# A change to a kernel

A Trainium2 kernel in raw Bass. Each change is traced through the code before it is run; then its result is given, and at the end why.

## The inputs

From the reference program:

~~~python
kernel_name = 'mk_seq_postln_d1_jaxref_r8_e687d2'
_drawn_inputs = setup_inputs
def setup_inputs(seed: int=0):
    np.random.seed(seed)
    _w = jnp.asarray
    def _L0_attn_setup():
        import jax, jax.numpy as jnp
        import numpy as np
        DIM = 128
        HEADS = 16
        HEAD_DIM = DIM // HEADS
        FEAT = 32
        B, N = (4, 512)
        def _elu1(x):
            return jnp.where(x > 0, x + 1.0, jnp.exp(x))
        key = jax.random.key(seed)
        k_x, k_qkv, k_proj, k_wo, k_bo = jax.random.split(key, 5)
        x = jax.random.normal(k_x, (B, N, DIM), dtype=jnp.float32)
        w_qkv = jax.random.normal(k_qkv, (DIM, 3 * DIM), dtype=jnp.float32) * (1.0 / np.sqrt(DIM))
        proj_matrix = jax.random.normal(k_proj, (HEADS, HEAD_DIM, FEAT), dtype=jnp.float32) * (1.0 / np.sqrt(HEAD_DIM))
        w_out = jax.random.normal(k_wo, (DIM, DIM), dtype=jnp.float32) * (1.0 / np.sqrt(DIM))
        b_out = jax.random.normal(k_bo, (DIM,), dtype=jnp.float32) * 0.01
        return {'x': x, 'w_qkv': w_qkv, 'proj_matrix': proj_matrix, 'w_out': w_out, 'b_out': b_out}
    _L0_attn_in = _L0_attn_setup()
    def _L0_ffn_setup():
        import jax, jax.numpy as jnp
        import numpy as np
        B, S, H, F, E = (4, 256, 128, 512, 8)
        key = jax.random.key(seed)
        ks = jax.random.split(key, 8)
        s = 1.0 / np.sqrt(H)
        sf = 1.0 / np.sqrt(F)
        return {'x': jax.random.normal(ks[0], (B, S, H), jnp.float32), 'wr': jax.random.uniform(ks[1], (H, E), jnp.float32, -s, s), 'br': jax.random.uniform(ks[2], (E,), jnp.float32, -s, s), 'w1': jax.random.uniform(ks[3], (E, H, F), jnp.float32, -s, s), 'b1': jax.random.uniform(ks[4], (E, F), jnp.float32, -s, s), 'w2': jax.random.uniform(ks[5], (E, F, H), jnp.float32, -sf, sf), 'b2': jax.random.uniform(ks[6], (E, H), jnp.float32, -sf, sf)}
    _L0_ffn_in = _L0_ffn_setup()
    _d = {'L0_attn_x': _L0_attn_in['x'], 'L0_attn_w_qkv': _L0_attn_in['w_qkv'], 'L0_attn_proj_matrix': _L0_attn_in['proj_matrix'], 'L0_attn_w_out': _L0_attn_in['w_out'], 'L0_attn_b_out': _L0_attn_in['b_out'], 'L0_ffn_wr': _L0_ffn_in['wr'], 'L0_ffn_br': _L0_ffn_in['br'], 'L0_ffn_w1': _L0_ffn_in['w1'], 'L0_ffn_b1': _L0_ffn_in['b1'], 'L0_ffn_w2': _L0_ffn_in['w2'], 'L0_ffn_b2': _L0_ffn_in['b2']}
    _x0 = _d['L0_attn_x']
    _d['L0_attn_x'] = jax.random.normal(jax.random.fold_in(jax.random.key(seed), 1), (4, 1024, 128), dtype=_x0.dtype)
    del _x0
    return _d
def setup_inputs(seed=0):
    import zlib
    import numpy as np
    out = dict(_drawn_inputs(seed))
    spreads = {}
    factors = {'L0_ffn_b1': 3.144}
    for name, (base, spread) in spreads.items():
        noise = np.random.default_rng([zlib.crc32(name.encode()), seed]).standard_normal(out[name].shape)
        drawn = base * np.exp(spread * noise) if base else spread * noise
        out[name] = jnp.asarray(drawn.astype(out[name].dtype))
    for name, factor in factors.items():
        out[name] = (out[name] * factor).astype(out[name].dtype)
    return out
~~~

## The kernel

This version passes the check below. Parts that the changes do not touch are left out, as marked.

~~~python
from contextlib import ExitStack
import concourse.bass as bass
from concourse import mybir
F32 = mybir.dt.float32
F32R = mybir.dt.float32r
BF16 = mybir.dt.bfloat16
I32 = mybir.dt.int32
U32 = mybir.dt.uint32
ALU = mybir.AluOpType
ACT = mybir.ActivationFunctionType
AX = mybir.AxisListType
ENG = mybir.EngineType
P = 128
LN_EPS = 1e-5
DEN_EPS = 1e-8
def build(nc, x, w_qkv, proj, w_out, b_out, wr, br, w1, b1, w2, b2, out):
    B, N, D = x.shape
    H, HD, F = proj.shape
    E, _, FF = w1.shape
    T = B * N // P
    TB = N // P
    GT = 4
    G = T // GT
    NF = H * F
    C = NF // P
    HC = H // C
    CD = HC * HD
    FC = FF // P
    NT = T + E - 1
    CAP = B * N + P
    RW = D + 4
    NO_TOKEN = 1 << 20
# ... lines 33 to 36 left out
    sorted_rows = nc.dram_tensor("sorted_rows", [E * CAP, RW], F32, kind="Internal").ap()
    ctx = ExitStack()
    with ctx:
        def sb(name, shape, dt=F32):
            return ctx.enter_context(nc.sbuf_tensor(name, shape, dt))
        def sem(name):
            return ctx.enter_context(nc.semaphore(name))
        pair = [ctx.enter_context(nc.psum_tensor(f"pair{i}", [P, 1024], F32)) for i in range(3)]
        bank = [pair[i // 2][:, (i % 2) * 512:(i % 2 + 1) * 512] for i in range(6)]
        bank += [ctx.enter_context(nc.psum_tensor(f"bank{i}", [P, 512], F32)) for i in range(6, 8)]
        ident = sb("ident", [P, P])
        before = sb("before", [P, P], BF16)
# ... lines 49 to 61 left out
        block_mask = sb("block_mask", [P, 2 * D])
        ones_kv = sb("ones_kv", [P, CD])
        den_eps = sb("den_eps", [P, 1])
# ... lines 65 to 71 left out
        WB = 6
        w1_slot = sb("w1_slot", [P, WB, FF])
        WX = FF + D + FC
# ... lines 75 to 83 left out
        KB = 4
        kfeat = sb("kfeat", [P, KB, NF])
        VB = 2 * GT
        vals = sb("vals", [P, VB, D + E])
        x_score = sb("x_score", [P, T, E])
        kvT = sb("kvT", [P, 2 * D])
        kv_diag = sb("kv_diag", [P, B * 2 * D])
        QB = 3
        XR = 4
        qexp = sb("qexp", [P, QB, 512])
        qfeat = sb("qfeat", [P, 2, C, 512])
        den_inv = sb("den_inv", [P, 2, 512])
        newton = sb("newton", [P, 512])
        attnT = sb("attnT", [P, 2, GT * P])
        res = sb("res", [P, 2, GT, D])
        stats = sb("stats", [P, GT, 6])
        mean_var = sb("mean_var", [P, 2, GT, 2])
        var_eps = sb("var_eps", [P, 2, GT])
        rstd = sb("rstd", [P, 2, GT])
        shift = sb("shift", [P, 2, GT])
        x1 = sb("x1", [P, XR, GT, RW])
        mid_score = sb("mid_score", [P, 2, GT, E])
# ... lines 106 to 120 left out
        kept = sb("kept", [1, E - 1])
        base = sb("base", [1, 1])
        tiles_end = sb("tiles_end", [1, E + 1])
        jump = sb("jump", [1, E - 1])
# ... lines 125 to 133 left out
        PR = 8
        PC = 3
        NPF = E * CAP // (P * PR * PC)
        assert NPF * P * PR * PC == E * CAP
        pad_rows = sb("pad_rows", [P, PR, RW])
        XS = 12
        NY = 4
        xs = sb("xs", [P, XS, RW])
        RB = 4
        NP = (NT + 1) // 2
# ... lines 144 to 157 left out
        zeroed = sem("zeroed")
# ... lines 159 to 188 left out
        xb_done = sem("xb_done")
        q_pre = sem("q_pre")
        q_exp = sem("q_exp")
        q_done = sem("q_done")
        attn_pre = sem("attn_pre")
        log_ready = sem("log_ready")
        inv_ready = sem("inv_ready")
        newton_ready = sem("newton_ready")
        rden_ready = sem("rden_ready")
        attnT_ready = sem("attnT_ready")
        out_pre = sem("out_pre")
        res_ready = sem("res_ready")
        stats_ready = sem("stats_ready")
        mv_ready = sem("mv_ready")
        ve_ready = sem("ve_ready")
        rstd_ready = sem("rstd_ready")
        shift_ready = sem("shift_ready")
        number_ready = sem("number_ready")
        x1_ready = sem("x1_ready")
# ... lines 208 to 235 left out
        TAB_A, TAB_B = 14, 16
        def reach(eng, s, count):
            if not isinstance(count, int) or count > 0:
                eng.wait_ge(s, count)
        def offset(eng, kind, table, t, most):
            if t == 0:
                eng.wait_ge(tab_step, TAB_A)
            if t == NA:
                eng.wait_ge(tab_step, TAB_A + TAB_B)
            return nc.values_load(table[0:1, t:t + 1], engines=(kind,), min_val=0, max_val=most,
                                  skip_runtime_bounds_check_because="made on the chip from counts that add up")
        def product(out, weights, moving, spans, start=True):
            for w, m in ((0, 0), (0, 1), (1, 0)):
                for to, of in spans:
                    last = nc.tensor.matmul(out[:, to], weights[:, w, :], moving[:, m, of], start=(start and w + m == 0), stop=(w == 1))
            return last
        HALF = NF // 2
        UT, UB = T // 2, TB // 2
# ... lines 254 to 258 left out
        def kvT_pair(b):
            return ((b + 1) * TB + 4) % 3 if b < B - 1 else 2
# ... lines 261 to 263 left out
        num_bank, den_bank = bank[3], bank[6]
# ... lines 265 to 267 left out
        GA = 5
        NA = -((E * (P - 1) - GA * GT * P) // P)
        FIRST_PART = 2
        PARTS = 5
# ... lines 272 to 274 left out
        def _(sp):
            sp.dma_start(wqkv_sb[:, :], w_qkv).then_inc(const_in, 16)
            sp.dma_start(proj_sb[:, :], proj.rearrange("h d f -> (h d) f")).then_inc(const_in, 16)
            def load_x(g):
                sp.dma_start(x_all[:, g * GT:(g + 1) * GT, :], x_groups[g]).then_inc(x_loaded[g], 16)
# ... lines 280 to 290 left out
            def prefill(n):
                sp.dma_start(empty_rows[n], pad_rows[:, :, :].rearrange("p r w -> p (r w)").unsqueeze(1).to_broadcast([P, PC, PR * RW])
                             ).then_inc(prefilled, 16)
# ... lines 294 to 301 left out
            def load_rows(t):
                reach(sp, xs_turned, t - XS + 1)
                if t >= XS:
                    sp.wait_ge(stored[t % NY], 16 * ((t - XS) // NY + 1))
                at = offset(sp, ENG.SP, row_tab, t, E * CAP - P)
                sp.dma_start(xs[:, t % XS, :], sorted_rows[bass.ds(at, P), :]).then_inc(xs_loaded[t % XS], 16)
                reach(sp, hid_pre, t - WB + 1)
                at = offset(sp, ENG.SP, e_tab, t, (E - 1) * FF)
                sp.dma_start(w1_slot[:, t % WB, :], w1_pieces[bass.ds(at, FF), :].rearrange("(p c) d -> p (c d)", c=FC)
                             ).then_inc(w1_loaded[t % WB], 16)
            for i in range(XR):
# ... lines 313 to 320 left out
        def _(pool):
            g_ = nc.gpsimd
            g_.memset(ident[:, :], 1.0).then_inc(zeroed, 1)
            g_.memset(before[:, :], 1.0).then_inc(zeroed, 1)
            g_.memset(head_mask[:, :], 1.0).then_inc(zeroed, 1)
            g_.memset(ones_bf[:, :], 1.0)
            g_.memset(ones_kv[:, :], 1.0)
            g_.memset(mean_of[:, :], 1.0 / D)
            g_.memset(den_eps[:, :], DEN_EPS)
            g_.memset(zero[:, :], 0.0)
            g_.memset(minus_one[:, :], -1.0)
            g_.memset(share[:, :], 1.0 / P)
            g_.memset(block_mask[:, :], 1.0).then_inc(zeroed, 1)
            g_.memset(onehot[:, :, :], 0.0)
            g_.memset(minus_half[:, :], -0.5)
            g_.memset(x1[:, :, :, :], 0.0).then_inc(zeroed, 1)
            g_.memset(pad_rows[:, :, :], 0.0).then_inc(zeroed, 1)
            g_.memset(ones_e[:, :], 1.0)
            g_.memset(tiles_end[:, :], 0.0)
            pool.wait_ge(zeroed, 6)
            g_.affine_select(out=ident[:, :], in_=ident[:, :], compare_op=ALU.is_equal, fill=0.0, base=0,
                             pattern=[[-1, P]], channel_multiplier=1)
            g_.affine_select(out=before[:, :], in_=before[:, :], compare_op=ALU.is_gt, fill=0.0, base=0,
                             pattern=[[1, P]], channel_multiplier=-1)
            g_.affine_select(out=head_mask[:, :], in_=head_mask[:, :], compare_op=ALU.is_ge, fill=0.0, base=0,
                             pattern=[[-HD, H]], channel_multiplier=1).then_inc(zeroed, 1)
            g_.affine_select(out=block_mask[:, :], in_=block_mask[:, :], compare_op=ALU.is_ge, fill=0.0, base=0,
                             pattern=[[0, 2 * C], [-F, HC], [0, HD]], channel_multiplier=1).then_inc(zeroed, 1)
            pool.wait_ge(zeroed, 8)
            g_.affine_select(out=head_mask[:, :], in_=head_mask[:, :], compare_op=ALU.is_ge, fill=0.0, base=HD - 1,
                             pattern=[[HD, H]], channel_multiplier=-1)
            g_.affine_select(out=block_mask[:, :], in_=block_mask[:, :], compare_op=ALU.is_ge, fill=0.0, base=F - 1,
                             pattern=[[0, 2 * C], [F, HC], [0, HD]], channel_multiplier=-1)
            g_.iota(expert_no[:, :], pattern=[[1, E]], base=0, channel_multiplier=0, allow_small_or_imprecise_dtypes=True)
            g_.iota(region[:, :], pattern=[[CAP, E]], base=0, channel_multiplier=0, allow_small_or_imprecise_dtypes=True)
            g_.iota(next_row[:, :], pattern=[[CAP, E]], base=0, channel_multiplier=0, allow_small_or_imprecise_dtypes=True)
            g_.iota(tile_no[:, :], pattern=[[1, NT]], base=0, channel_multiplier=0, allow_small_or_imprecise_dtypes=True)
            g_.iota(region_up[:, :], pattern=[[CAP, E]], base=1 - P, channel_multiplier=0, allow_small_or_imprecise_dtypes=True)
            g_.iota(pad_rows[:, :, D:D + 1].bitcast(I32), pattern=[[0, PR], [0, 1]], base=NO_TOKEN, channel_multiplier=0).then_inc(pool_consts, 1)
            def residual_base(g):
                tiles = slice(g * GT, (g + 1) * GT)
                if g == 0:
                    pool.wait_ge(const_in, 16 * 7)
                pool.wait_ge(x_turned, (g + 1) * GT)
                g_.tensor_tensor(x_all[:, tiles, :], x_all[:, tiles, :],
                                 bout_sb[:, :].unsqueeze(1).to_broadcast([P, GT, D]), ALU.add).then_inc(xb_done, 1)
                at = g * GT % VB
                pool.wait_ge(v_ready, (g + 1) * GT)
                pool.wait_ge(wout_ready, 2)
                g_.tensor_tensor(x_score[:, tiles, :], vals[:, at:at + GT, D:D + E],
                                 bout_score[:, :].unsqueeze(1).to_broadcast([P, GT, E]), ALU.add).then_inc(xw_ready, 1)
            def inverse_deviation(g):
                par = g % 2
                pool.wait_ge(ve_ready, g + 1)
                reach(pool, x1_ready, g - 1)
                g_.tensor_tensor(rstd[:, par, :], var_eps[:, par, :], minus_half[:, :], ALU.pow).then_inc(rstd_ready, 1)
            def token_numbers(g):
                ring = g % XR
                if g >= XR:
                    pool.wait_ge(scattered[ring], 16 * GT * (g // XR))
                g_.iota(x1[:, ring, :, D:D + 1].bitcast(I32), pattern=[[P, GT], [0, 1]], base=g * GT * P,
                        channel_multiplier=1).then_inc(number_ready, 1)
            def scatter(g, tiles):
                ring = g % XR
                pool.wait_ge(dest_ready, g + 1)
                pool.wait_ge(x1_ready, g + 1)
                pool.wait_ge(number_ready, g + 1)
                if g == 0:
                    pool.wait_ge(prefilled, 16 * NPF)
                for i in tiles:
                    g_.indirect_dma_start(out=sorted_rows, out_offset=bass.IndirectOffsetOnAxis(ap=dest[:, ring, i:i + 1], axis=0),
                                          in_=x1[:, ring, i, :], in_offset=None).then_inc(scattered[ring], 16)
            def group_step(s):
                if 0 <= s - 2 < G:
                    token_numbers(s - 2)
                    inverse_deviation(s - 2)
                if 0 <= s - 3 < G:
                    scatter(s - 3, range(GT))
            last_token = pool.to_reg(B * N - 1)
            def inverse_deviations(j):
                n = min(2, NT - 2 * j)
                pool.wait_ge(ve3_ready, j + 1)
                reach(pool, y_ready, 2 * (j - 1))
                g_.tensor_tensor(rstd3[:, j % 2, 0:n], ve3[:, j % 2, 0:n], minus_half[:, 0:n], ALU.pow).then_inc(rstd3_ready, 1)
            def store(t):
                pool.wait_ge(y_ready, t + 1)
                g_.indirect_dma_start(out=out_rows, out_offset=bass.IndirectOffsetOnAxis(ap=xs[:, t % XS, D:D + 1].bitcast(I32), axis=0),
                                      in_=y[:, t % NY, :], in_offset=None, bounds_check=last_token,
                                      oob_is_err=False).then_inc(stored[t % NY], 16)
            def tile_step(s):
                if s == NT - 1:
                    inverse_deviations(s // 2)
                if 0 <= s - 2 < NT:
                    store(s - 2)
                if s % 2 == 1 and 0 <= s < NT - 1:
                    inverse_deviations(s // 2)
# ... lines 417 to 433 left out
            for i in range(NY):
                pool.wait_ge(stored[i], 16 * len(range(i, NT, NY)))
        @block.tensor
        def _(pe):
# ... lines 438 to 440 left out
            for i in range(2):
                nc.tensor.transpose(bank[0][:, i * P:(i + 1) * P], wqkv_sb[:, i * D:(i + 1) * D], ident[:, :]).then_inc(w_turned, 1)
            mm(bank[3][:, 0:E], mean_of[:, :], wr_sb[:, :], start=True, stop=True).then_inc(wr_mean, 1)
            nc.tensor.transpose(bank[4][:, 0:P], wout_sb[:, 0:D], ident[:, :]).then_inc(wout_turned, 1)
            pe.wait_ge(b1_in, 16)
# ... lines 446 to 448 left out
            for i in (1, 0):
                mm(bank[1 + i][:, :], wT[:, i, :], proj_diag[:, :, :].rearrange("p h f -> p (h f)"),
                   start=True, stop=True).then_inc(w_feat_pre, 1)
            pe.wait_ge(woutT_ready, 1)
            pe.wait_ge(wr_mid_ready, 1)
            mm(bank[5][:, 0:E], woutT[:, :], wr_mid[:, :], start=True, stop=True)
            mm(bank[5][:, E:2 * E], bout_col[:, :].to_broadcast([P, P]), wr_mid[:, :], start=True, stop=True).then_inc(wout_pre, 1)
            def turn_pair(u):
                pe.wait_ge(x_loaded[2 * u // GT], 16)
                reach(pe, xT_low, u)
                for t in (2 * u, 2 * u + 1):
                    nc.tensor.transpose(xT_bank[:, t % 2 * P:(t % 2 + 1) * P], x_all[:, t, :], ident[:, :]).then_inc(x_turned, 1)
# ... lines 461 to 473 left out
            def add_kv(t):
# ... lines 475 to 479 left out
                for a in range(2):
                    for k in range(C):
                        heads = slice(k * CD, (k + 1) * CD)
                        last = mm(kv_bank[heads, a * P:(a + 1) * P], ones_kv[:, :] if a else vals[:, t % VB, heads],
                                  kfeat[:, t % KB, k * P:(k + 1) * P],
                                  start=(t % TB == 0 and a == 0), stop=(t % TB == TB - 1), skip_group_check=True)
                last.then_inc(kv_added, 1)
            def turn_kv(b):
                pe.wait_ge(kvT_kept, b + 1)
                pe.wait_ge(k_done, min((b + 1) * TB + 2, T))
                for a in range(2):
                    last = nc.tensor.transpose(kvT_part[kvT_pair(b)][:, a * P:(a + 1) * P], kvT[:, a * P:(a + 1) * P], ident[:, :])
                last.then_inc(kvT_turned, 1)
            for u in range(-2, UT + 3):
                if u > UB and u % UB == 2:
# ... lines 495 to 503 left out
            def q_chunk(g, k):
                n = g * C + k
                reach(pe, q_done, n - QB + 1)
                mm(q_bank[n % QB][:, :], ones_bf[:, :], share[:, :].to_broadcast([P, 512]), start=True, stop=False)
                product(q_bank[n % QB], wq_part[:, :, k * P:(k + 1) * P], xT_all[:, :, g * 512:(g + 1) * 512],
                        [(slice(0, 512), slice(0, 512))], start=False).then_inc(q_pre, 1)
            def attend(g):
                b = g * GT // TB
                pe.wait_ge(q_done, C * (g + 1))
                pe.wait_ge(kv_kept, B)
                reach(pe, attnT_ready, g)
                for a in range(2):
                    for k in range(C):
                        heads = slice(k * CD, (k + 1) * CD)
                        at = (b * 2 + a) * D + k * CD
                        last = mm((den_bank, num_bank)[a == 0][heads, :], kv_diag[:, at:at + CD], qfeat[:, g % 2, k, :],
                                  start=True, stop=True, skip_group_check=True)
                last.then_inc(attn_pre, 1)
            def project(g):
                pe.wait_ge(attnT_ready, g + 1)
                reach(pe, res_ready, g)
                reach(pe, mid_ready, g)
                for i in range(GT):
                    last = mm(o_tiles[:, i // 2, i % 2, :], attnT[:, g % 2, i * P:(i + 1) * P], wout_sb[:, :],
                              start=True, stop=True)
                last.then_inc(out_pre, 1)
            def ranks(g):
                pe.wait_ge(onehot_ready, g + 1)
                reach(pe, next_ready, g)
                reach(pe, row_ready, g)
                slots = s_bank[:, 64:64 + (GT + 1) * E]
                mm(slots, before[:, :], onehot[:, :, :].rearrange("p i e -> p (i e)"), start=True, stop=False)
                for i in range(GT):
                    last = mm(s_bank[:, 64 + (i + 1) * E:64 + (GT + 1) * E], ones_bf[:, :],
                              onehot[:, i:i + 1, :].to_broadcast([P, GT - i, E]), start=False, stop=(i == GT - 1))
                last.then_inc(rank_pre, 1)
            def group_step(s):
                if s < G:
                    q_chunk(s, 0)
                    q_chunk(s, 1)
                if 0 <= s - 3 < G:
                    ranks(s - 3)
                if s < G:
                    q_chunk(s, 2)
                if 0 <= s - 2 < G:
                    project(s - 2)
                if s < G:
                    q_chunk(s, 3)
                if 0 <= s - 1 < G:
                    attend(s - 1)
            w_at = {}
            def weights_of(t):
                w_at[t] = offset(pe, ENG.PE, w_tab, t, (E - 1) * WX)
                if t == 0:
                    pe.wait_ge(ffn_in, 16 * (FC + 1))
            def turn(t):
                pe.wait_ge(xs_loaded[t % XS], 16 * (t // XS + 1))
                reach(pe, xsT_ready, t)
                nc.tensor.transpose(xs_bank[:, 0:P], xs[:, t % XS, 0:D], ident[:, :]).then_inc(xs_turned, 1)
            def up(t):
                pe.wait_ge(xsT_ready, t + 1)
                pe.wait_ge(w1_loaded[t % WB], 16 * (t // WB + 1))
                reach(pe, hT_ready, FC * (t - 1))
                for k in range(FC):
                    last = mm(h_bank[t % 2][:, k * P:(k + 1) * P], w1_slot[:, t % WB, k * P:(k + 1) * P], xsT[:, t % 2, :],
                              start=True, stop=True)
                last.then_inc(hid_pre, 1)
            def down(t):
                if t == 0:
                    pe.wait_ge(attnT_ready, G)
                if t == 2:
                    pe.wait_ge(res_ready, G)
                    pe.wait_ge(mid_ready, G)
                reach(pe, yx_ready, t - 3)
                for k in range(FC):
                    pe.wait_ge(hT_ready, FC * t + k + 1)
                    last = mm(y_bank[t % 4][:, 0:D], hT[:, t % 2, k * P:(k + 1) * P],
                              w2_sb[:, bass.ds(w_at[t] + k * D, D)], start=(k == 0), stop=(k == FC - 1))
                last.then_inc(y_pre, 1)
            def tile_step(s):
                if s + 2 < NT:
                    turn(s + 2)
                if 0 <= s + 1 < NT:
                    up(s + 1)
                if s + 2 < NT:
                    weights_of(s + 2)
                if 0 <= s < NT:
                    down(s)
            for s in range(G):
                group_step(s)
            ranks(G - 3)
            attend(G - 1)
            project(G - 2)
            tile_step(-2)
            project(G - 1)
            tile_step(-1)
            ranks(G - 2)
            for s in range(NT):
                tile_step(s)
                if s == 1:
                    ranks(G - 1)
        @block.scalar
        def _(act):
            a_ = nc.scalar
            a_.preload_act_table_set("natural_log_exp_and_others")
            act.wait_ge(w_turned, 2)
            a_.copy(wT[:, :, :].rearrange("p a b -> p (a b)"), bank[0][:, 0:2 * P]).then_inc(w_turn_kept, 1)
            act.wait_ge(wout_turned, 1)
            a_.copy(woutT[:, :], bank[4][:, 0:P]).then_inc(woutT_ready, 1)
            a_.copy(wkv_part[:, 0, NF:NF + D], wqkv_sb[:, 2 * D:3 * D]).then_inc(w_high, 1)
            for i in (1, 0):
                act.wait_ge(w_feat_pre, 2 - i)
                a_.copy((wq_part, wkv_part)[i][:, 0, 0:NF], bank[1 + i][:, :]).then_inc(w_high, 1)
            act.wait_ge(pool_consts, 1)
            def keep_xT(u):
                act.wait_ge(x_turned, 2 * u + 2)
                a_.copy(xT_all[:, 0, 2 * u * P:(2 * u + 2) * P], xT_bank[:, 0:2 * P]).then_inc(xT_high, 1)
            def exp_keys(t):
                act.wait_ge(kv_pre, t + 1)
                reach(act, k_done, t - 2)
                e = kexp[:, t % 3, :].rearrange("p (a f) -> p a f", a=2)
                if t % 2:
                    a_.activation(e, keys[t % 3], ACT.Relu, bias=zero[:, :], scale=-1.0).then_inc(k_neg, 1)
                    act.wait_ge(k_neg, t // 2 + 1)
                    a_.activation(kexp[:, t % 3, :], kexp[:, t % 3, :], ACT.Exp, bias=zero[:, :], scale=-1.0).then_inc(k_exp, 1)
                else:
                    a_.activation(e, keys[t % 3], ACT.Exp).then_inc(k_exp, 1)
            def keep_values(t):
                if t >= VB:
                    act.wait_ge(kv_added, t - VB + 1)
                    act.wait_ge(xw_ready, (t - VB) // GT + 1)
                a_.copy(vals[:, t % VB, :], values[t % 3]).then_inc(v_ready, 1)
            def keep_kvT(b):
                act.wait_ge(kv_added, (b + 1) * TB)
                reach(act, kvT_turned, b)
                a_.copy(kvT[:, :], kv_bank[:, 0:2 * P]).then_inc(kvT_kept, 1)
            for u in range(-2, UT + 2):
                if u > UB and u % UB == 1:
# ... lines 642 to 647 left out
                    keep_xT(u + 2)
            def exp_q(g, k):
                n = g * C + k
                act.wait_ge(q_pre, n + 1)
                reach(act, q_done, n - QB + 1)
                a_.activation(qexp[:, n % QB, :], q_bank[n % QB][:, :], ACT.Exp, bias=minus_one[:, :]).then_inc(q_exp, 1)
            def inverse(g):
                act.wait_ge(attn_pre, g + 1)
                reach(act, rden_ready, g - 1)
                a_.activation(den_inv[:, g % 2, :], den_bank[:, :], ACT.Ln, bias=den_eps[:, :]).then_inc(log_ready, 1)
                act.wait_ge(log_ready, g + 1)
                a_.activation(den_inv[:, g % 2, :], den_inv[:, g % 2, :], ACT.Exp, bias=zero[:, :], scale=-1.0).then_inc(inv_ready, 1)
            def layer_norm(g):
                par = g % 2
                act.wait_ge(shift_ready, g + 1)
                act.wait_ge(number_ready, g + 1)
                for i in range(GT):
                    last = a_.activation(x1[:, g % XR, i, 0:D], res[:, par, i, :], ACT.Identity,
                                         bias=shift[:, par, i:i + 1], scale=rstd[:, par, i:i + 1])
                last.then_inc(x1_ready, 1)
            def group_step(s):
                if s < G:
                    exp_q(s, 0)
                    exp_q(s, 1)
                if s < G:
                    exp_q(s, 2)
                if s < G:
                    exp_q(s, 3)
                if 0 <= s - 1 < G:
                    inverse(s - 1)
                if 0 <= s - 2 < G:
                    layer_norm(s - 2)
            w_at = {}
            def tile_step(s):
                if s + 2 < NT:
                    t = s + 2
                    act.wait_ge(xs_turned, t + 1)
                    reach(act, hid_pre, t - 1)
                    a_.copy(xsT[:, t % 2, :], xs_bank[:, 0:P]).then_inc(xsT_ready, 1)
                    w_at[t] = offset(act, ENG.Activation, w_tab, t, (E - 1) * WX)
                if 0 <= s + 1 < NT:
                    t = s + 1
                    if t == 0:
                        act.wait_ge(b1_ready, 1)
                        act.wait_ge(attn_pre, G)
                    reach(act, y_pre, t - 1)
                    act.wait_ge(hid_pre, t + 1)
                    for k in range(FC):
                        a_.activation(hT[:, t % 2, k * P:(k + 1) * P], h_bank[t % 2][:, k * P:(k + 1) * P], ACT.Gelu,
                                      bias=w2_sb[:, bass.ds(w_at[t] + (FF + D + k), 1)]).then_inc(hT_ready, 1)
            for s in range(G):
                group_step(s)
            inverse(G - 1)
            layer_norm(G - 2)
            tile_step(-2)
            tile_step(-1)
            layer_norm(G - 1)
            for s in range(NT):
                tile_step(s)
        @block.vector
        def _(dve):
            v = nc.vector
            dve.wait_ge(pool_consts, 1)
# ... lines 711 to 732 left out
            def low_part(u):
                cols = slice(2 * u * P, (2 * u + 2) * P)
                dve.wait_ge(xT_high, u + 1)
                v.tensor_tensor(xT_all[:, 1, cols], xT_bank[:, 0:2 * P], xT_all[:, 0, cols].bitcast(F32),
                                ALU.subtract).then_inc(xT_low, 1)
            def features(t):
# ... lines 739 to 744 left out
                if t > TB and t % TB == 4:
                    keep_kv(t // TB - 1)
                reach(dve, kv_added, t - KB + 1)
                dve.wait_ge(v_ready, t + 1)
                if t % 2:
# ... lines 750 to 752 left out
            def keep_kv(b):
                dve.wait_ge(kvT_turned, b + 1)
                v.tensor_tensor(kv_diag[:, b * 2 * D:(b + 1) * 2 * D], kvT_part[kvT_pair(b)], block_mask[:, :],
                                ALU.mult).then_inc(kv_kept, 1)
            for u in range(-2, UT):
# ... lines 758 to 760 left out
                if u + 2 < UT:
                    low_part(u + 2)
            keep_kv(B - 1)
            def q_features(g, k):
                n = g * C + k
                dve.wait_ge(q_exp, n + 1)
                reach(dve, attn_pre, g - 1)
                v.scalar_tensor_tensor(qfeat[:, g % 2, k, :], q_bank[n % QB][:, :], 1.0, qexp[:, n % QB, :],
                                       ALU.max, ALU.min).then_inc(q_done, 1)
            def normalise_attn(g):
                dve.wait_ge(inv_ready, g + 1)
                v.scalar_tensor_tensor(newton[:, :], den_bank[:, :], DEN_EPS, den_inv[:, g % 2, :],
                                       ALU.add, ALU.mult).then_inc(newton_ready, 1)
                dve.wait_ge(newton_ready, g + 1)
                v.scalar_tensor_tensor(newton[:, :], newton[:, :], 2.0, den_inv[:, g % 2, :],
                                       ALU.subtract, ALU.mult).then_inc(rden_ready, 1)
                dve.wait_ge(rden_ready, g + 1)
                reach(dve, out_pre, g - 1)
                v.scalar_tensor_tensor(attnT[:, g % 2, :], num_bank[:, :], -1.0, newton[:, :],
                                       ALU.mult, ALU.mult).then_inc(attnT_ready, 1)
            def residual(g):
                par = g % 2
                dve.wait_ge(out_pre, g + 1)
                dve.wait_ge(xb_done, g + 1)
                reach(dve, x1_ready, g - 1)
                v.tensor_tensor(res[:, par, :, :].rearrange("p (a i) d -> p a i d", a=2), o_tiles[:, :, :, 0:D],
                                x_all[:, g * GT:(g + 1) * GT, :].rearrange("p (a i) d -> p a i d", a=2), ALU.add).then_inc(res_ready, 1)
                dve.wait_ge(xw_ready, g + 1)
                v.tensor_tensor(mid_score[:, par, :, :].rearrange("p (a i) d -> p a i d", a=2), o_tiles[:, :, :, D:D + E],
                                x_score[:, g * GT:(g + 1) * GT, :].rearrange("p (a i) d -> p a i d", a=2),
                                ALU.add).then_inc(mid_ready, 1)
                dve.wait_ge(res_ready, g + 1)
                for i in range(GT):
                    last = v.bn_stats(stats[:, i, :], res[:, par, i, :])
                last.then_inc(stats_ready, 1)
                dve.wait_ge(stats_ready, g + 1)
                for i in range(GT):
                    last = v.bn_aggr(mean_var[:, par, i, :], stats[:, i, :])
                last.then_inc(mv_ready, 1)
                dve.wait_ge(mv_ready, g + 1)
                v.tensor_scalar(var_eps[:, par, :], mean_var[:, par, :, 1], LN_EPS, None, ALU.add).then_inc(ve_ready, 1)
            def shift_of(g):
                par = g % 2
                dve.wait_ge(rstd_ready, g + 1)
                reach(dve, x1_ready, g - 1)
                v.scalar_tensor_tensor(shift[:, par, :], mean_var[:, par, :, 0], -1.0, rstd[:, par, :],
                                       ALU.mult, ALU.mult).then_inc(shift_ready, 1)
            def route(g):
                par = g % 2
                dve.wait_ge(rstd_ready, g + 1)
                dve.wait_ge(mid_ready, g + 1)
                v.tensor_tensor(scaled[:, :, :], mid_score[:, par, :, :], rstd[:, par, :].unsqueeze(2).to_broadcast([P, GT, E]),
                                ALU.mult).then_inc(scaled_ready, 1)
                dve.wait_ge(scaled_ready, g + 1)
                v.tensor_tensor(score[:, :, :], scaled[:, :, :],
                                br_sb[:, :].unsqueeze(1).to_broadcast([P, GT, E]), ALU.add).then_inc(score_ready, 1)
                dve.wait_ge(score_ready, g + 1)
                for i in range(GT):
                    last = v.max(top[:, i, :], score[:, i, :])
                last.then_inc(top_ready, 1)
                dve.wait_ge(top_ready, g + 1)
                for i in range(GT):
                    last = v.max_index(top_at[:, i, :], top[:, i, :], score[:, i, :])
                last.then_inc(top_at_ready, 1)
                dve.wait_ge(top_at_ready, g + 1)
                v.tensor_tensor(onehot[:, 0:GT, :], expert_no[:, :].unsqueeze(1).to_broadcast([P, GT, E]),
                                top_at[:, :, 0:1].to_broadcast([P, GT, E]), ALU.is_equal).then_inc(onehot_ready, 1)
            def rows(g):
                ring = g % XR
                dve.wait_ge(rank_pre, g + 1)
                if g:
                    dve.wait_ge(next_ready, g)
                slots = s_bank[:, 64:64 + (GT + 1) * E].rearrange("p (i e) -> p i e", e=E)
                v.tensor_tensor(row_of[:, :, :], slots[:, 0:GT, :], next_row[:, :].unsqueeze(1).to_broadcast([P, GT, E]),
                                ALU.add).then_inc(row_ready, 1)
                dve.wait_ge(row_ready, g + 1)
                v.tensor_tensor(next_row[:, :], slots[:, GT, :], next_row[:, :], ALU.add).then_inc(next_ready, 1)
                v.tensor_tensor(row_pick[:, :, :], row_of[:, :, :], onehot[:, 0:GT, :], ALU.mult).then_inc(pick_ready, 1)
                dve.wait_ge(pick_ready, g + 1)
                if g >= XR:
                    dve.wait_ge(scattered[ring], 16 * GT * (g // XR))
                with nc.allow_low_precision(reason="row numbers are exact integers"):
                    v.tensor_reduce(dest[:, ring, :], row_pick[:, :, :], AX.X, ALU.add).then_inc(dest_ready, 1)
            def group_step(s):
                if 0 <= s - 2 < G:
                    normalise_attn(s - 2)
                if s < G:
                    q_features(s, 0)
                    q_features(s, 1)
                    q_features(s, 2)
                if 0 <= s - 2 < G:
                    residual(s - 2)
                if 0 <= s - 3 < G:
                    rows(s - 3)
                if s < G:
                    q_features(s, 3)
                if 0 <= s - 2 < G:
                    shift_of(s - 2)
                    route(s - 2)
            done = [0]
            def then(ins):
                done[0] += 1
                ins.then_inc(tab_step, 1)
                dve.wait_ge(tab_step, done[0])
            def tiles_of_experts(start):
                then(v.tensor_tensor(used_i[:, :], next_row[0:1, :], start[0:1, :], ALU.subtract))
                then(v.tensor_scalar(tiles_i[:, :], used_i[:, :], P.bit_length() - 1, None, ALU.arith_shift_right))
                then(v.tensor_copy(tiles_f[:, :], tiles_i[:, :]))
            def ends_passed(tiles, n):
                then(v.tensor_tensor(past[:, tiles, :], tile_no[:, tiles].unsqueeze(2).to_broadcast([1, n, E - 1]),
                                     tiles_end[:, 1:E].unsqueeze(1).to_broadcast([1, n, E - 1]), ALU.is_ge))
            def experts_of_tiles(tiles, n):
                then(v.tensor_reduce(t_expert[:, tiles], past[:, tiles, :], AX.X, ALU.add))
                then(v.tensor_tensor(past_jump[:, tiles, :], past[:, tiles, :],
                                     jump[:, :].unsqueeze(1).to_broadcast([1, n, E - 1]), ALU.mult))
                then(v.tensor_reduce(t_jump[:, tiles], past_jump[:, tiles, :], AX.X, ALU.add))
            def weights_of_tiles(tiles):
                then(v.tensor_scalar(e_tab[:, tiles], t_expert[:, tiles], float(FF), None, ALU.mult))
                then(v.tensor_scalar(w_tab[:, tiles], t_expert[:, tiles], float(WX), None, ALU.mult))
            def first_tables():
                tiles = slice(0, NA)
                dve.wait_ge(next_ready, GA)
                tiles_of_experts(region)
                then(v.tensor_tensor_scan(tiles_end[:, 1:E + 1], ones_e[:, :], tiles_f[:, :], 0.0, ALU.mult, ALU.add))
                then(v.tensor_scalar(tiles_end[:, :], tiles_end[:, :], float(NA), None, ALU.min))
                then(v.tensor_tensor(first_tiles[:, :], tiles_end[:, 1:E + 1], tiles_end[:, 0:E], ALU.subtract))
                then(v.tensor_scalar(jump[:, :], first_tiles[:, 0:E - 1], -float(P), float(CAP), ALU.mult, ALU.add))
                ends_passed(tiles, NA)
                experts_of_tiles(tiles, NA)
                then(v.scalar_tensor_tensor(row_tab[:, tiles], tile_no[:, tiles], float(P), t_jump[:, tiles], ALU.mult, ALU.add))
                weights_of_tiles(tiles)
                assert done[0] == TAB_A
# ... lines 893 to 913 left out
            def residual_of_tile(t):
# ... lines 915 to 923 left out
                if par or t == NT - 1:
                    j, n = t // 2, par + 1
                    dve.wait_ge(mv3_ready, t + 1)
                    reach(dve, rstd3_ready, j - 1)
                    v.tensor_scalar(ve3[:, j % 2, 0:n], mv3[:, ring + 1 - n:ring + 1, 1], LN_EPS, None, ALU.add).then_inc(ve3_ready, 1)
            def normalise_tile(t):
                ring = t % RB
                dve.wait_ge(rstd3_ready, t // 2 + 1)
                if t >= NY:
                    dve.wait_ge(stored[t % NY], 16 * (t // NY))
                v.tensor_scalar(y[:, t % NY, :], res3[:, ring, :], mv3[:, ring, 0:1], rstd3[:, t // 2 % 2, t % 2:t % 2 + 1],
                                ALU.subtract, ALU.mult).then_inc(y_ready, 1)
            def tile_step(s):
                if s + 2 < NT:
                    if s + 2 == 0:
                        dve.wait_ge(ffn_in, 16 * (FC + 1))
                    w_at[s + 2] = offset(dve, ENG.DVE, w_tab, s + 2, (E - 1) * WX)
                if 0 <= s < NT:
                    residual_of_tile(s)
                if 2 <= s < NT and s % 2 == 0:
                    normalise_tile(s - 2)
                    normalise_tile(s - 1)
                if s == NT:
                    normalise_tile(s - 1)
            for s in range(G):
                group_step(s)
            normalise_attn(G - 2)
            first_tables()
            residual(G - 2)
            normalise_attn(G - 1)
            rows(G - 3)
            shift_of(G - 2)
            route(G - 2)
            tile_step(-2)
            tile_step(-1)
            residual(G - 1)
            rows(G - 2)
            shift_of(G - 1)
            route(G - 1)
            for s in range(NT + 1):
                tile_step(s)
                if s == 1:
                    rows(G - 1)
                if FIRST_PART <= s < FIRST_PART + PARTS:
                    last_tables(s - FIRST_PART)
_INS = ['L0_attn_x', 'L0_attn_w_qkv', 'L0_attn_proj_matrix', 'L0_attn_w_out', 'L0_attn_b_out', 'L0_ffn_wr',
        'L0_ffn_br', 'L0_ffn_w1', 'L0_ffn_b1', 'L0_ffn_w2', 'L0_ffn_b2']
_OUTS = [((4, 1024, 128), 'float32')]
def kernel(**inputs):
# ... lines 973 to 978 left out
    for name in _INS:
        a = _np.ascontiguousarray(inputs[name])
        arrays[f"in_{name}_dram"] = a
        args.append(nc.dram_tensor(f"in_{name}_dram", a.shape, _mybir.dt.from_np(a.dtype), kind="ExternalInput").ap())
    for i, (shape, dtype) in enumerate(_OUTS):
        dt = _mybir.dt.from_np(_np.dtype(dtype))
        args.append(nc.dram_tensor(f"out_{i}_dram", shape, dt, kind="ExternalOutput").ap())
# ... lines 986 to 990 left out
~~~

## The check

Each version is built for the chip and then run in the instruction-level simulator with its race detector on. The run must end, and the outputs must be finite and agree with the reference within bounds. A version can fail by a data race, a semaphore race, a deadlock, NaN or inf, wrong values, a read of memory that it has not written, or a refusal by the build. The simulator fills memory that was never written with NaN and refuses most reads of bytes that still belong to an earlier tile. The race detector takes semaphore waits and drains, with what follows from them, as order. Queue order serves between TensorE's matmuls and transposes, except in the row-tile case below; on another engine it does not order a compute instruction's write after an earlier compute instruction's read, whatever the distance. It also counts as data races, when nothing orders them, two engines on one PSUM bank and 32-partition quadrant, reads included; two matmuls from different row tiles of one tiling mode into one bank and quadrant; and two Pool instructions in which different Q7 cores both read or both write the same 16 partitions, the cores being counted from each operand's start partition. A wait on an engine's compute instruction covers its earlier compute instructions. Most reads of SBUF or PSUM bytes last written under another tensor's name are refused, padding included.

## Change 1, to the kernel above

~~~diff
--- before.py
+++ after.py
@@ -92,8 +92,10 @@
         XR = 4
         qexp = sb("qexp", [P, QB, 512])
         qfeat = sb("qfeat", [P, 2, C, 512])
-        den_inv = sb("den_inv", [P, 2, 512])
-        newton = sb("newton", [P, 512])
+        den_inv = sb("den_inv", [P, 2, P])
+        newton = sb("newton", [P, P])
+        spread = sb("spread", [P, P])
+        den_over = sb("den_over", [P, 512])
         attnT = sb("attnT", [P, 2, GT * P])
         res = sb("res", [P, 2, GT, D])
         stats = sb("stats", [P, GT, 6])
@@ -195,6 +197,8 @@
         inv_ready = sem("inv_ready")
         newton_ready = sem("newton_ready")
         rden_ready = sem("rden_ready")
+        den_spread = sem("den_spread")
+        over_ready = sem("over_ready")
         attnT_ready = sem("attnT_ready")
         out_pre = sem("out_pre")
         res_ready = sem("res_ready")
@@ -331,26 +335,33 @@
             g_.memset(minus_one[:, :], -1.0)
             g_.memset(share[:, :], 1.0 / P)
             g_.memset(block_mask[:, :], 1.0).then_inc(zeroed, 1)
+            g_.memset(spread[:, :], 1.0).then_inc(zeroed, 1)
             g_.memset(onehot[:, :, :], 0.0)
             g_.memset(minus_half[:, :], -0.5)
             g_.memset(x1[:, :, :, :], 0.0).then_inc(zeroed, 1)
             g_.memset(pad_rows[:, :, :], 0.0).then_inc(zeroed, 1)
             g_.memset(ones_e[:, :], 1.0)
             g_.memset(tiles_end[:, :], 0.0)
-            pool.wait_ge(zeroed, 6)
+            pool.wait_ge(zeroed, 7)
             g_.affine_select(out=ident[:, :], in_=ident[:, :], compare_op=ALU.is_equal, fill=0.0, base=0,
                              pattern=[[-1, P]], channel_multiplier=1)
             g_.affine_select(out=before[:, :], in_=before[:, :], compare_op=ALU.is_gt, fill=0.0, base=0,
                              pattern=[[1, P]], channel_multiplier=-1)
             g_.affine_select(out=head_mask[:, :], in_=head_mask[:, :], compare_op=ALU.is_ge, fill=0.0, base=0,
                              pattern=[[-HD, H]], channel_multiplier=1).then_inc(zeroed, 1)
-            g_.affine_select(out=block_mask[:, :], in_=block_mask[:, :], compare_op=ALU.is_ge, fill=0.0, base=0,
-                             pattern=[[0, 2 * C], [-F, HC], [0, HD]], channel_multiplier=1).then_inc(zeroed, 1)
-            pool.wait_ge(zeroed, 8)
+            g_.affine_select(out=block_mask[:, 0:D], in_=block_mask[:, 0:D], compare_op=ALU.is_ge, fill=0.0, base=0,
+                             pattern=[[0, C], [-F, HC], [0, HD]], channel_multiplier=1).then_inc(zeroed, 1)
+            g_.affine_select(out=block_mask[:, D:2 * D], in_=block_mask[:, D:2 * D], compare_op=ALU.is_ge, fill=0.0, base=0,
+                             pattern=[[P, C], [0, 2], [-F, H]], channel_multiplier=1).then_inc(zeroed, 1)
+            g_.affine_select(out=spread[:, :], in_=spread[:, :], compare_op=ALU.is_equal, fill=0.0, base=0,
+                             pattern=[[0, 1], [-1, H], [0, HD]], channel_multiplier=1).then_inc(zeroed, 1)
+            pool.wait_ge(zeroed, 11)
             g_.affine_select(out=head_mask[:, :], in_=head_mask[:, :], compare_op=ALU.is_ge, fill=0.0, base=HD - 1,
                              pattern=[[HD, H]], channel_multiplier=-1)
-            g_.affine_select(out=block_mask[:, :], in_=block_mask[:, :], compare_op=ALU.is_ge, fill=0.0, base=F - 1,
-                             pattern=[[0, 2 * C], [F, HC], [0, HD]], channel_multiplier=-1)
+            g_.affine_select(out=block_mask[:, 0:D], in_=block_mask[:, 0:D], compare_op=ALU.is_ge, fill=0.0, base=F - 1,
+                             pattern=[[0, C], [F, HC], [0, HD]], channel_multiplier=-1)
+            g_.affine_select(out=block_mask[:, D:2 * D], in_=block_mask[:, D:2 * D], compare_op=ALU.is_ge, fill=0.0, base=F - 1,
+                             pattern=[[-P, C], [0, 2], [F, H]], channel_multiplier=-1)
             g_.iota(expert_no[:, :], pattern=[[1, E]], base=0, channel_multiplier=0, allow_small_or_imprecise_dtypes=True)
             g_.iota(region[:, :], pattern=[[CAP, E]], base=0, channel_multiplier=0, allow_small_or_imprecise_dtypes=True)
             g_.iota(next_row[:, :], pattern=[[CAP, E]], base=0, channel_multiplier=0, allow_small_or_imprecise_dtypes=True)
@@ -512,13 +523,23 @@
                 pe.wait_ge(q_done, C * (g + 1))
                 pe.wait_ge(kv_kept, B)
                 reach(pe, attnT_ready, g)
-                for a in range(2):
-                    for k in range(C):
-                        heads = slice(k * CD, (k + 1) * CD)
-                        at = (b * 2 + a) * D + k * CD
-                        last = mm((den_bank, num_bank)[a == 0][heads, :], kv_diag[:, at:at + CD], qfeat[:, g % 2, k, :],
-                                  start=True, stop=True, skip_group_check=True)
+                for k in range(C):
+                    heads = slice(k * CD, (k + 1) * CD)
+                    at = b * 2 * D + k * CD
+                    mm(num_bank[heads, :], kv_diag[:, at:at + CD], qfeat[:, g % 2, k, :],
+                       start=True, stop=True, skip_group_check=True)
+                for k in range(C):
+                    at = (b * 2 + 1) * D + k * CD
+                    for i in range(GT):
+                        last = mm(den_bank[i * CD:(i + 1) * CD, 0:P], kv_diag[:, at:at + CD], qfeat[:, g % 2, k, i * P:(i + 1) * P],
+                                  start=(k == 0), stop=(k == C - 1), skip_group_check=True)
                 last.then_inc(attn_pre, 1)
+            def spread_inverse(g):
+                pe.wait_ge(rden_ready, g + 1)
+                for i in range(GT):
+                    rows_of_tile = slice(i * CD, (i + 1) * CD)
+                    last = mm(den_bank[:, i * P:(i + 1) * P], spread[rows_of_tile, :], newton[rows_of_tile, :], start=True, stop=True)
+                last.then_inc(den_spread, 1)
             def project(g):
                 pe.wait_ge(attnT_ready, g + 1)
                 reach(pe, res_ready, g)
@@ -541,6 +562,8 @@
                 if s < G:
                     q_chunk(s, 0)
                     q_chunk(s, 1)
+                if 0 <= s - 2 < G:
+                    spread_inverse(s - 2)
                 if 0 <= s - 3 < G:
                     ranks(s - 3)
                 if s < G:
@@ -592,9 +615,11 @@
             for s in range(G):
                 group_step(s)
             ranks(G - 3)
+            spread_inverse(G - 2)
             attend(G - 1)
             project(G - 2)
             tile_step(-2)
+            spread_inverse(G - 1)
             project(G - 1)
             tile_step(-1)
             ranks(G - 2)
@@ -654,9 +679,13 @@
             def inverse(g):
                 act.wait_ge(attn_pre, g + 1)
                 reach(act, rden_ready, g - 1)
-                a_.activation(den_inv[:, g % 2, :], den_bank[:, :], ACT.Ln, bias=den_eps[:, :]).then_inc(log_ready, 1)
+                a_.activation(den_inv[:, g % 2, :], den_bank[:, 0:P], ACT.Ln, bias=den_eps[:, :]).then_inc(log_ready, 1)
                 act.wait_ge(log_ready, g + 1)
                 a_.activation(den_inv[:, g % 2, :], den_inv[:, g % 2, :], ACT.Exp, bias=zero[:, :], scale=-1.0).then_inc(inv_ready, 1)
+            def keep_spread(g):
+                act.wait_ge(den_spread, g + 1)
+                reach(act, attnT_ready, g)
+                a_.copy(den_over[:, :], den_bank[:, :]).then_inc(over_ready, 1)
             def layer_norm(g):
                 par = g % 2
                 act.wait_ge(shift_ready, g + 1)
@@ -669,6 +698,8 @@
                 if s < G:
                     exp_q(s, 0)
                     exp_q(s, 1)
+                if 0 <= s - 2 < G:
+                    keep_spread(s - 2)
                 if s < G:
                     exp_q(s, 2)
                 if s < G:
@@ -697,7 +728,9 @@
                                       bias=w2_sb[:, bass.ds(w_at[t] + (FF + D + k), 1)]).then_inc(hT_ready, 1)
             for s in range(G):
                 group_step(s)
+            keep_spread(G - 2)
             inverse(G - 1)
+            keep_spread(G - 1)
             layer_norm(G - 2)
             tile_step(-2)
             tile_step(-1)
@@ -767,16 +800,18 @@
                 reach(dve, attn_pre, g - 1)
                 v.scalar_tensor_tensor(qfeat[:, g % 2, k, :], q_bank[n % QB][:, :], 1.0, qexp[:, n % QB, :],
                                        ALU.max, ALU.min).then_inc(q_done, 1)
-            def normalise_attn(g):
+            def inverse_of_den(g):
                 dve.wait_ge(inv_ready, g + 1)
-                v.scalar_tensor_tensor(newton[:, :], den_bank[:, :], DEN_EPS, den_inv[:, g % 2, :],
+                reach(dve, den_spread, g)
+                v.scalar_tensor_tensor(newton[:, :], den_bank[:, 0:P], DEN_EPS, den_inv[:, g % 2, :],
                                        ALU.add, ALU.mult).then_inc(newton_ready, 1)
                 dve.wait_ge(newton_ready, g + 1)
                 v.scalar_tensor_tensor(newton[:, :], newton[:, :], 2.0, den_inv[:, g % 2, :],
                                        ALU.subtract, ALU.mult).then_inc(rden_ready, 1)
-                dve.wait_ge(rden_ready, g + 1)
+            def normalise_attn(g):
+                dve.wait_ge(over_ready, g + 1)
                 reach(dve, out_pre, g - 1)
-                v.scalar_tensor_tensor(attnT[:, g % 2, :], num_bank[:, :], -1.0, newton[:, :],
+                v.scalar_tensor_tensor(attnT[:, g % 2, :], num_bank[:, :], -1.0, den_over[:, :],
                                        ALU.mult, ALU.mult).then_inc(attnT_ready, 1)
             def residual(g):
                 par = g % 2
@@ -843,10 +878,13 @@
                     v.tensor_reduce(dest[:, ring, :], row_pick[:, :, :], AX.X, ALU.add).then_inc(dest_ready, 1)
             def group_step(s):
                 if 0 <= s - 2 < G:
-                    normalise_attn(s - 2)
+                    inverse_of_den(s - 2)
                 if s < G:
                     q_features(s, 0)
                     q_features(s, 1)
+                if 0 <= s - 2 < G:
+                    normalise_attn(s - 2)
+                if s < G:
                     q_features(s, 2)
                 if 0 <= s - 2 < G:
                     residual(s - 2)
@@ -947,11 +985,13 @@
                     normalise_tile(s - 1)
             for s in range(G):
                 group_step(s)
+            inverse_of_den(G - 2)
             normalise_attn(G - 2)
             first_tables()
             residual(G - 2)
+            inverse_of_den(G - 1)
+            rows(G - 3)
             normalise_attn(G - 1)
-            rows(G - 3)
             shift_of(G - 2)
             route(G - 2)
             tile_step(-2)
~~~

### Trace

1. The diff, hunk by hunk.
   - SBUF: `den_inv` becomes [P,2,128] and `newton` [P,128]; `spread` [P,128] and `den_over` [P,512] are new. Per partition: 4096+2048 bytes become 1024+512+512+2048, which is smaller.
   - Semaphores: `den_spread` and `over_ready` are new.
   - Pool: a `spread` memset; `block_mask` selects split into halves; a `spread` select; `zeroed` waits 6→7 and 8→11.
   - PE `attend`: the denominator goes to `den_bank[i*32:(i+1)*32, 0:128]`, accumulated over k. New `spread_inverse` writes `den_bank[:, i*P:(i+1)*P]`, and is called in the steps and the tail.
   - ACT: `inverse` reads `den_bank[:, 0:P]`; new `keep_spread` copies `den_bank` to `den_over`.
   - DVE: `normalise_attn` is split into `inverse_of_den` and `normalise_attn`; the tail is reordered.

2. Constants: D=128, H=16, HD=8, F=32, C=4, CD=32, HC=4, GT=4, G=8, TB=8. `den_bank` is `bank[6]`, one 2 KiB bank.

3. Pool counts. Increments before the first wait: ident, before, head_mask, block_mask, spread, x1 and pad_rows make 7, as awaited. Then head_mask, two block halves and spread make 11, as awaited. The later in-place selects of both halves follow that wait. `spread` is complete by `zeroed` 11, before `pool_consts`, which ACT and DVE wait on; the PE's `rden_ready` wait follows from DVE work. Initialisation closes.

4. Is the second mask half right? Column dup*16+h of block k keeps p + 128k - 32h between 0 and 31, so feature 128k+p must belong to head h. The moved data: `add_kv` with a=1 uses `ones_kv`, so all 32 rows of block k hold the same feature sums, and after the transpose all 32 columns do. Masked, each head appears twice. For tile i, partition 32i+16dup+h then sums over k the denominator of head h. This is right.

5. Accumulation in `attend`: for k=0, i=0..3 use `start=True`, each in its own quadrant. The Trainium skill's PSUM page gives a zero region of the bank times the quadrants written, so tile i's clear does not touch tile j. k=1..3 add on the same 128 columns. The weights span all 128 rows, so there is one row tile and four column tiles, in different quadrants. No conflict here.

6. Life of `den_bank`. `attend(g)` waits `reach(pe, attnT_ready, g)`. The copy of the previous group ends before `over_ready`, which `normalise_attn` waits for before `attnT_ready`. ACT's Ln and DVE's first read finish before `rden_ready`, which `spread_inverse` waits on as g+1. ACT's copy waits `den_spread` g+1. Cross-engine order on the bank closes.

7. SBUF reuse. `newton` is rewritten after `reach(dve, den_spread, g)`: for g=1 it waits 1, so group 0's matmuls are done. `den_over` is rewritten after `reach(act, attnT_ready, g)`. `den_inv` has two slots, guarded by `reach(act, rden_ready, g - 1)`; the second `newton` instruction, its last reader, gives that count. Closed.

8. Inside `spread_inverse`, what orders the four matmuls among themselves?
   - i=0: weights `spread[0:32, :]`, moving `newton[0:32, :]`, output `den_bank[:, 0:128]`.
   - i=1: rows 32:64, output `den_bank[:, 128:256]`.
   - i=2: rows 64:96, output columns 256:384.
   - i=3: rows 96:128, output columns 384:512.

   The contraction is 32 rows, so the operands' start partitions 0, 32, 64 and 96 put them in four different row tiles of one tiling mode. Each output covers all 128 partitions, hence all four quadrants, of the same bank 6. Disjoint columns do not help: the skill's PSUM page says different row tiles may not access one bank at once, and that software must order them; measured, such writes raise the collision error. The check also excludes row tiles from queue order. The only wait is `pe.wait_ge(rden_ready, g + 1)`, ahead of all four; only the last matmul increments `den_spread`. There is no wait between i=0 and i=1. This is a race in the first call, at PE step s=2 for g=0, and it repeats for every g.

9. Could something else make the four one row tile? Each of them takes `spread[rows_of_tile, :]` and `newton[rows_of_tile, :]` with `rows_of_tile = slice(i * CD, (i + 1) * CD)`, so the start partitions differ. The `mm` definition is left out, but the slices passed to it fix the rows.

10. Contents of `spread`: the select keeps 1.0 where p - h equals 0, column 8h+d. With h in 0..15 only partitions 0..15 keep ones. Rows 32:64, 64:96 and 96:128 are all zero. So for i=1,2,3 the product is 0, and `den_over` columns 128:512 are 0. The attention output of three tiles in four would vanish, without NaN. For i=0, rows 16..31 are zero, so the duplicate heads drop out and the value is right. This is a second, certain fault: finite wrong values, seen only at the output comparison.

11. Deadlock, middle step s=4. PE runs q_chunk 0 and 1, then `spread_inverse(2)` waiting `rden_ready` 3. DVE's `inverse_of_den(2)` waits `inv_ready` 3, from ACT's `inverse(2)` at the end of step 3. ACT's `keep_spread(2)` comes after exp_q 0 and 1, which PE issued before the spread. DVE runs q_features 0 and 1, then `normalise_attn(2)`; `project(2)` follows q_chunk 2. No cycle.

12. Tail. PE: `spread_inverse(6)`, `attend(7)` after `attnT_ready` 7, `project(6)`, `tile_step(-2)`, `spread_inverse(7)`. ACT: `keep_spread(6)`, `inverse(7)`, `keep_spread(7)`, `layer_norm(6)`. DVE: `inverse_of_den(6)`, `normalise_attn(6)`, `first_tables`, `residual(6)`, `inverse_of_den(7)`, `rows(5)`, `normalise_attn(7)`. `first_tables` waits `next_ready` 5, given by rows 0..4 inside the steps. `turn(0)` needs tables and loaded rows; the SP lines that start loads are partly left out, but the printed waits show nothing here resting on group 7. `rows(5)` has `ranks(5)` issued earlier on PE. No cycle appears.

13. Weighing. The row-tile writes of step 8 are unordered in the first group on every schedule, while the zero rows of step 10 show only when outputs are compared. The forecast is a data race in PSUM, bank 6, between consecutive matmuls of `spread_inverse`, met first.

Verdict before the run: it fails with a data race (chance of passing: 2 in 100).

### Result

The version failed with a data race.

~~~text
PsumBankConflict: PSUM bank conflict (core 0): PE WRITE(bank6) and the earlier PE WRITE(bank6) both use PSUM bank 6, partitions 0-31, and nothing orders them: the earlier instruction is PE instruction #558 and engine PE is only synchronized with PE instructions through #549. PSUM collision: two Tensor Engine matmuls from different row tiles (stationary operands at SBUF partitions 0 and 32, tiling mode 32x128) write the same PSUM bank quadrant (partitions 0-127 and 0-127) without ordering. The PE array runs different row tiles of one tiling mode concurrently; on trn2 this is NRT error 1004 (PSUM_COLLISION) at 4 or more fp32 columns per matmul and silently wrong sums at 1-2 columns.
Prior Instruction I-1998 :  PE Matmult wait:S[rden_ready]>=1 out=[dt.float32@bank6_set:[[512, 128], [1, 128]]] in=[dt.float32@newton_set:[[128, 32], [1, 128]], dt.float32@spread_set:[[128, 32], [1, 128]]] start_tensor_calc=True stop_tensor_calc=True tile_size=(32, 128) tile_position=(0, 0) 
Current Instruction I-1999 :  PE Matmult out=[dt.float32@bank6_set+128:[[512, 128], [1, 128]]] in=[dt.float32@newton_set+4096:[[128, 32], [1, 128]], dt.float32@spread_set+4096:[[128, 32], [1, 128]]] start_tensor_calc=True stop_tensor_calc=True tile_size=(32, 128) tile_position=(32, 0) 
~~~

## Trying a fix

Steps 8 and 10 found both faults. Instructions I-1998 and I-1999 are i=0 and i=1 in bank 6, `tile_position` (0, 0) and (32, 0). This repair uses one row tile and ones at partition 32i+h; four full-height selectors over all of `newton` supply both.

~~~diff
--- before.py
+++ after.py
@@ -95,5 +95,5 @@
         den_inv = sb("den_inv", [P, 2, P])
         newton = sb("newton", [P, P])
-        spread = sb("spread", [P, P])
+        spread = sb("spread", [P, GT * P])
         den_over = sb("den_over", [P, 512])
         attnT = sb("attnT", [P, 2, GT * P])
@@ -355,5 +355,5 @@
                              pattern=[[P, C], [0, 2], [-F, H]], channel_multiplier=1).then_inc(zeroed, 1)
             g_.affine_select(out=spread[:, :], in_=spread[:, :], compare_op=ALU.is_equal, fill=0.0, base=0,
-                             pattern=[[0, 1], [-1, H], [0, HD]], channel_multiplier=1).then_inc(zeroed, 1)
+                             pattern=[[-CD, GT], [-1, H], [0, HD]], channel_multiplier=1).then_inc(zeroed, 1)
             pool.wait_ge(zeroed, 11)
             g_.affine_select(out=head_mask[:, :], in_=head_mask[:, :], compare_op=ALU.is_ge, fill=0.0, base=HD - 1,
@@ -538,6 +538,6 @@
                 pe.wait_ge(rden_ready, g + 1)
                 for i in range(GT):
-                    rows_of_tile = slice(i * CD, (i + 1) * CD)
-                    last = mm(den_bank[:, i * P:(i + 1) * P], spread[rows_of_tile, :], newton[rows_of_tile, :], start=True, stop=True)
+                    cols = slice(i * P, (i + 1) * P)
+                    last = mm(den_bank[:, cols], spread[:, cols], newton[:, :], start=True, stop=True)
                 last.then_inc(den_spread, 1)
             def project(g):
~~~

Every spread matmul now contracts 128 rows from partition 0, so queue order covers the four. Column 8h+d of selector i picks only partition 32i+h, whose inverse is finite. The four buffers take 5632 bytes per partition against 6144 before the change, and the semaphore counts stay. The remaining risk is a tail wait hidden in left-out SP lines, since `spread_inverse(G - 1)` follows `tile_step(-2)`; the printed waits show no cycle. Chance of passing: 86 in 100.

The patched version passed the check.

The pass confirms that the three hunks together remove the conflict and give right values in the simulator, though the patched version was not run on a chip. It proves no hunk alone. The patch cures both faults and keeps the packed inverse. It gives up the 32-row contractions and takes 1536 more bytes per partition for `spread`. Waits between the four matmuls would also order them, but the ones would still need mending.

## Why change 1 failed

The deciding rule comes from the check's text and the Trainium skill's PSUM page: matmuls from different row tiles of one tiling mode may not access one PSUM bank and quadrant at once, and software has to order them, since queue order does not. Before the change no printed line wrote `den_bank` from 32-row slices: `attend` contracted all 128 partitions, in one row tile, and DVE used the inverse without a second matmul.

The second fault's rule is that `affine_select` with `is_equal` keeps a value only where its index expression is 0, so a selector read at partition 32i needs a term that moves with i.

A chip would be harmed too: the PSUM page measured error 1004 at 4 or more columns per matmul, and here there are 128; the failing version on a chip was not run.

The trace in hindsight. Step 8 decided it, and the message settles the doubt in step 9 about the unprinted `mm`.

Step 10's second fault holds on recount. The failing run stopped before showing it; the patched version does not have it, since its pattern adds -32 per tile.

Step 12 leaned on partly left-out SP lines. The patched version keeps the same tail, mask halves and semaphores, and its pass supports steps 3 to 7, 11 and 12 in the simulator.

To carry over. When a change slices the contraction partitions of matmuls so that two of them fall in different row tiles of one tiling mode, such as slices of 32 rows at 0 and 32 here, check that their outputs do not share a PSUM bank and quadrant without a wait or an explicit drain; disjoint columns and PE queue order do not separate such row tiles.
